# A change to a kernel

A Trainium2 kernel in raw Bass. Each change is traced through the code before it is run; then its result is given, and at the end why.

## The inputs

From the reference program:

~~~python
kernel_name = 'mk_gnn_resnorm_d4_gnn_r64_5759e9'
~~~

The reference program's inputs, by name, type and shape:

~~~text
x: float32 [100000, 32]
src: int32 [25000]
dst: int32 [25000]
edge_attr3_2x32: float32 [25000, 2, 32]
edge_attr_3: float32 [25000, 3]
edge_attr_32: float32 [25000, 32]
edge_weight: float32 [25000]
L0_gnn_w1: float32 [1, 64]
L0_gnn_b1: float32 [64]
L0_gnn_w2: float32 [64, 384]
L0_gnn_b2: float32 [384]
L2_gnn_W1: float32 [96, 64]
L2_gnn_b1: float32 [64]
L2_gnn_W2: float32 [64, 32]
L2_gnn_b2: float32 [32]
L3_gnn_W1: float32 [32, 32]
L3_gnn_b1: float32 [32]
L3_gnn_W2s: float32 [32, 64]
L3_gnn_b2s: float32 [64]
L3_gnn_W2d: float32 [32, 64]
L3_gnn_b2d: float32 [64]
L3_gnn_attn: float32 [1, 2, 32]
~~~

## The kernel

This version passes the check below. Parts that the changes do not touch are left out, as marked.

~~~python
from contextlib import ExitStack
from functools import partial
from math import pi, sqrt
import concourse.bass as bass
from concourse import mybir
N_NODES, FEAT = 100000, 32
N_EDGES = 25000
P = 128
T = -(-N_EDGES // P)
E_PAD = P * T
FULL = N_EDGES // T
EVEN = FULL // 16 * 16
# ... lines 13 to 17 left out
SKIP = 1 << 20
HID0, PATHS = 64, 384
HEADS, HF = 2, 64
EPS = 1e-5
BIG = 1e38
ONE_VAR, ONE_EPS = 1 / 1.5625, EPS / 1.5625
# ... lines 24 to 29 stand in the diff
FEW2 = 24
FEWEST2 = 22
FIRST_OUT = [12, 24, 36]
TOP = -(-T // 8) * 8
SLOTS = 2
WINDOWS = [(0, 56, 24), (56, 56, 24), (112, 56, 24), (168, 28, 16)]
# ... lines 36 to 81 left out
def gnn_kernel(nc, x, src, dst, r_feat, rel, turned_attr, edge_weight, w1, b1, w2, b2,
               mlp_weights, g_w1, g_b1, g_w2s, g_b2s, g_w2d, g_b2d, attn, out):
    f32, i32, f16 = mybir.dt.float32, mybir.dt.int32, mybir.dt.float16
    ALU, ACT, AX = mybir.AluOpType, mybir.ActivationFunctionType, mybir.AxisListType.X
    with ExitStack() as ctx:
        def sb(name, shape, dt=f32):
            return ctx.enter_context(nc.sbuf_tensor(name, shape, dt))
# ... lines 89 to 98 left out
        A_dst = sb("A_dst", [P, T, FEAT])
        joined_words = sb("joined", [P, T * (HF + 1)])
# ... lines 101 to 103 left out
        joined = joined_words[:, T:].rearrange("p (t f) -> p t f", f=HF)
        J_src, J_dst = joined[:, :, 0:FEAT], joined[:, :, FEAT:HF]
# ... lines 106 to 111 left out
        work = sb("work", [P, T, HF])
# ... lines 113 to 116 left out
        def carver(of):
            at = [0]
            def carve(parts, *dims, dt=f32):
# ... lines 120 to 126 left out
                if dt is not f32:
# ... lines 128 to 166 left out
        ident = sb("ident", [P, P])
# ... lines 168 to 170 left out
        diag = sb("diag", [P, P])
        slot_key, slot_ones = diag[:, 0:FEW], diag[:, FEW:2 * FEW]
# ... lines 173 to 176 left out
        end_col = sb("end_col", [P, 32])
        w2_rows = sb("w2fold", [P, PATHS])
        w2fold = w2_rows[0:HID0 + 1, :]
        w1col = sb("w1col", [HID0 + 1, 1])
        b1col = sb("b1col", [HID0 + 1, 1])
# ... lines 182 to 190 stand in the diff
        nodes_w = sb("nodes_w", [P, 2 * P])
        nodes_t = sb("nodes_t", [P, P])
        zero_hot = sb("zero_hot", [P, P], f16)
        near_masks = sb("near_masks", [P, 6 * P], mybir.dt.uint8)
        far_masks = nodes_t[:].bitcast(mybir.dt.uint8)
        all_banks = ctx.enter_context(nc.psum_tensor("bank", [P, 8, 512], f32))
        banks = [all_banks[:, b, :] for b in range(8)]
# ... lines 198 to 201 left out
        pool_seq, consts_ready, dve_seq = sem("pool_seq"), sem("consts_ready"), sem("dve_seq")
# ... lines 203 to 238 left out
        cleared = sem("cleared")
# ... lines 240 to 243 left out
        a_act, a_used = sem("a_act"), sem("a_used")
# ... lines 245 to 248 left out
        res_mm, res_used = sem("res_mm"), sem("res_used")
# ... lines 250 to 253 left out
        prod_used, node_seq, a_weighed = sem("prod_used"), sem("node_seq"), sem("a_weighed")
        a_leaky = sem("a_leaky")
        final_ready, scattered = sem("final_ready"), sem("scattered")
        run_ready, first_sums = sem("run_ready"), sem("first_sums")
        cv = carver(msg_words[:, 0:T * FEAT])
        hi_hot = cv(P, HIST_SLOTS * 2, HI, dt=f16)
        rel_t = cv(P, T, 3)
        cv = carver(A_sum[:].rearrange("p t f -> p (t f)"))
        lo_hot = cv(P, HIST_SLOTS * 2, P, dt=f16)
        lo_far = cv(P, HIST_SLOTS, P, dt=f16)
        cv = carver(work_flat)
# ... lines 265 to 275 left out
        cv = carver(A_sum[:].rearrange("p t f -> p (t f)"))
        x_out = cv(P, XP_SLOTS, D_ROWS, FEAT + 1)
        cv = carver(work_flat)
# ... lines 279 to 283 left out
        cv = carver(A_sum[:].rearrange("p t f -> p (t f)"))
        keys, top, top_i = cv(P, 3, T), cv(P, 3, TOP), cv(P, 3, TOP, dt=i32)
        kept, run, before, run_end, spare = cv(P, T), cv(P, T), cv(P, T), cv(P, T), cv(P, TOP)
        flag = cv(P, TOP)
        short_row_i = dst_f[:].bitcast(i32)
        cv = carver(A_sum[:, 2 * FEW:T, :].rearrange("p t f -> p (t f)"))
# ... lines 290 to 292 left out
        cv = carver(tmp_flat)
# ... lines 294 to 317 left out
        cv = carver(A_sum[:, 0:2 * GATHER_CHUNK, :].rearrange("p t f -> p (t f)"))
# ... lines 319 to 322 left out
        cv = carver(work_flat)
# ... lines 324 to 328 left out
        cv = carver(work_flat[:, 3 * 1024 + T * FEAT:])
        piece_words.append(cv(P, PIECE_WORDS))
        piece_masks = [cv(P, PIECE_WORDS), cv(P, PIECE_WORDS)]
        piece_rows, piece_same = ([w.rearrange("p (f t) -> p f t", f=FEAT) for w in words]
                                  for words in (piece_words, piece_masks))
        turned_rows = tmp_flat
        cv = carver(tmp_flat)
# ... lines 336 to 342 stand in the diff
        sums_rows = run_rows.rearrange("p f t -> p t f")[:, 1:GATHER_CHUNK + 1, :]
        cv = carver(r3[:])
        quad_max, alpha = cv(P, SLOTS, 4, HEADS), cv(P, GATHER_CHUNK + ENDS, HEADS)
        cv = carver(dinv[:])
        win_to, win_tmp = cv(P, WINDOW, HEADS), cv(P, WINDOW, HEADS)
# ... lines 348 to 353 left out
        def pair(ap):
            return ap.rearrange("p a t -> p (a t)").rearrange("p (t h) -> p t h", h=HEADS)
        pair_a, pair_b = pair(small[:, 0:2, :]), pair(small[:, 2:4, :])
        pair_c, pair_d = pair(small2[:, 0:2, :]), pair(small2[:, 2:4, :])
        def bcast(ap, n):
            return ap.unsqueeze(len(ap.shape)).to_broadcast(list(ap.shape) + [n])
        def mid(ap, n):
            return ap.unsqueeze(1).to_broadcast([ap.shape[0], n, ap.shape[1]])
        main = "(p t) -> p t"
        main3 = "(p t) f -> p t f"
        def pipeline(eng, *steps, after={}, loop=False, head=0):
            lag = len(steps) - 1
            def turn(i, parity):
                for k, step in enumerate(steps):
                    if step is None or isinstance(i, int) and not 0 <= i - k < QUADS:
# ... lines 369 to 403 left out
        assert all(T + HF * a >= (FEAT + 1) * b for a, b in JOIN_PIECES[1:])
# ... lines 405 to 413 left out
        HOOKS = dict({f"move_{k}": k - STEPS for k in range(STEPS)}, soft_max=12, exp_scores=13, weights=13, exp_rows=14, normalise=15, turn=16, take_turned=17, product=18,
                     take_product=19, sums=20, add=21, square=22, variance=23, root=24, scale=25)
# ... lines 416 to 450 left out
        def node_rows(ap, c, parts):
            if parts == P:
                return ap[bass.ds(c * (P * D_ROWS), P * D_ROWS), :].rearrange("(p r) f -> p r f", p=P)
# ... lines 454 to 460 left out
        def _(sp):
# ... lines 462 to 479 left out
            sp.dma_start(wide[:, 0:T * FEAT], flat(A_dst[:])).then_inc(zeros_stored, 16)
            sp.dma_start(wide[:, T * FEAT:], A_dst[:, 0:T // FEAT + 1, :].rearrange("p t f -> p (t f)")[:, 0:T]).then_inc(zeros_stored, 16)
            for zeroed in (edge_sums, edge_sums2, tables[2]):
                sp.dma_start(zeroed.rearrange(main3, t=T), A_dst[:]).then_inc(zeros_stored, 16)
            sp.wait_ge(pads_ready, 3)
            row, col = "(a b) -> a b", "(a b) -> a b"
            for to, of in (
                (w2raw[0:HID0, :], w2), (w2raw[HID0:HID0 + 1, :], b2.rearrange(row, a=1)),
                (w1col[0:HID0, :], w1[0, :].rearrange(col, b=1)), (b1col[0:HID0, :], b1.rearrange(col, b=1)),
                (gw2[0:32, 0:HF], g_w2s), (gw2[0:32, HF:2 * HF], g_w2s), (gw2[32:64, HF:2 * HF], g_w2d),
# ... lines 490 to 496 stand in the diff
                sp.dma_start(to, of).then_inc(loaded_w, 16)
            def x_parts(c):
                return (P, D_ROWS) if c < D_CHUNKS else (TAIL_P, TAIL_ROWS)
            def load_x(c):
                parts, n_rows = x_parts(c)
# ... lines 502 to 563 left out
            exchange(3, A_dst)
# ... lines 565 to 568 left out
            exchange(4, A_dst, LAST_PIECES)
            edges = r_feat.rearrange("e h f -> e (h f)")
            def load_rf(q, slot, rest_row):
                sp.wait_ge(a_used, q + 1)
                for a, b in PIECES:
                    sp.dma_start(rf[a:b, slot], edges[a * T:b * T, :].rearrange("(p t) f -> p t f", t=T)
                                 [:, bass.ds(q * 4, 4), :]).then_inc(rf_in[slot], 16)
                sp.dma_start(rf[FULL:P, slot], edges[bass.ds(rest_row, 4), :].rearrange("(p t) f -> p t f", p=1)
# ... lines 577 to 590 left out
        def _(pool):
# ... lines 592 to 599 left out
            pool.memset(gw1[:], 0.0)
# ... lines 601 to 610 left out
            pool.memset(ident[:], 0.0).then_inc(pool_seq, 1)
            pool.wait_ge(pool_seq, 1)
            pool.affine_select(out=ident[:], in_=ident[:], compare_op=ALU.not_equal, fill=1.0, base=0,
# ... lines 614 to 628 left out
            def gather(column, of, idx, limit, done, columns=range(T), keep=None, cleared_tile=None):
                for t in columns:
                    if keep:
                        keep()
                    if cleared_tile is not None:
                        pause(cleared_tile)
                    pool.indirect_dma_start(
                        out=column(t), out_offset=None, in_=of,
                        in_offset=bass.IndirectOffsetOnAxis(ap=idx[:, t:t + 1], axis=0),
# ... lines 638 to 647 left out
            def gather_dst(columns, keep, cleared_tile=None):
                gather(lambda t: A_dst[:, t, :], x, dst_i, node_limit, lambda t: dst_rows[t // GATHER_CHUNK], columns,
# ... lines 650 to 658 left out
            gather(lambda t: pos_x[:, t:t + 1], pos_table, src_i, node_limit, lambda t: pos_rows, range(plain),
                   cleared_tile=gtmp[0:HF])
            for k in range(XP_SLOTS):
                pool.wait_ge(x_stored[k], 16 * len(range(k, D_CHUNKS + 1, XP_SLOTS)))
            gather(lambda t: src_wide[:, t, :], x_pos, src_i, node_limit, lambda t: src_rows[t // GATHER_CHUNK],
                   range(plain, T), cleared_tile=gtmp[0:HF])
            gather_dst(range(DST_FIRST * GATHER_CHUNK, T), None, gtmp[0:HF])
# ... lines 666 to 668 left out
            def short_columns(move, done, columns, keep=None):
                for t in columns:
                    if keep and keep(t):
                        pool.wait_ge(n_out, keep(t))
                    pause(gtmp[0:HF])
# ... lines 674 to 687 left out
            def second_columns(move):
                turns["second"] += 1
                for t in range(FEWEST2):
                    pause(gtmp[0:HF])
# ... lines 692 to 697 left out
            def take_short(column, of, idx):
                return lambda t: pool.indirect_dma_start(
                    out=column(t), out_offset=None, in_=of,
                    in_offset=bass.IndirectOffsetOnAxis(ap=idx[:, t:t + 1], axis=0),
                    bounds_check=edge_limit, oob_is_err=False)
            def put_short(of, idx, column):
                return lambda t: pool.indirect_dma_start(
                    out=of, out_offset=bass.IndirectOffsetOnAxis(ap=idx[:, t:t + 1], axis=0),
# ... lines 706 to 728 left out
            for k, of, order in zip((3, 4), compact, WINDOW_ORDER):
# ... lines 730 to 737 left out
                for i, w in enumerate(order):
# ... lines 739 to 742 left out
                    gather(lambda t: of[:, t, :], tables[k], pos_i, edge_limit, lambda t: here,
                           range(first, first + slots), cleared_tile=gtmp[0:HF])
            for i, c in enumerate(LAST_ORDER):
                pool.wait_ge(final_ready, i + 1)
                for t in range(T)[c] if isinstance(c, slice) else range(c * GATHER_CHUNK, (c + 1) * GATHER_CHUNK):
                    if i < 6:
                        pause(gtmp[0:HF])
                    pool.indirect_dma_start(
                        out=out, out_offset=bass.IndirectOffsetOnAxis(ap=out_i[:, t:t + 1], axis=0),
                        in_=A_dst[:, t, :], in_offset=None, bounds_check=node_limit,
                        oob_is_err=False).then_inc(scattered, 16)
        @block.scalar
        def _(act):
            done = {"root": 0, "square": 0, "norm": 0}
            def next_root(scale, bias=None):
                done["root"] += 1
                act.wait_ge(var_ready, done["root"])
                nc.scalar.activation(std[:], stat[:], ACT.Sqrt, scale=scale,
                                     bias=bias[:] if bias else 0.0).then_inc(std_ready, 1)
            def norm_steps(of, squares=A_sum, order=range(CHUNKS), scale=1.0 / FEAT, bias=eps_t):
# ... lines 763 to 767 left out
                def take_root(i):
                    act.wait_ge(f_var, base + i + 1)
                    nc.scalar.activation(chunk(std, order[i]), chunk(stat, order[i]), ACT.Sqrt, scale=scale,
# ... lines 771 to 779 left out
            for i in range(T // GATHER_CHUNK):
                for k in range(HIST_UNITS):
                    slot = k % HIST_SLOTS
                    act.wait_ge(onehots_used, i * HIST_UNITS + (k + 1))
                    t = bass.ds(i * GATHER_CHUNK + (2 * k + 1), 1)
                    far = lo_far[:, slot, :]
                    nc.scalar.activation(far, iota16[:, 0:P], ACT.Abs, bias=minus_lo[:, t]).then_inc(lo_seq, 1)
                    act.wait_ge(lo_seq, i * HIST_UNITS + (k + 1))
                    nc.scalar.activation(lo_hot[:, 2 * slot + 1, :], far, ACT.Relu, scale=-1.0,
                                         bias=ones[:, 0:1]).then_inc(lo_ready, 1)
            def copy_x(c):
# ... lines 791 to 798 left out
                nc.scalar.copy(to[:, :, FEAT], node_pos[0:parts, c * D_ROWS:c * D_ROWS + n_rows])
                nc.scalar.copy(to[:, :, 0:FEAT], x_in[0:parts, c % X_SLOTS, 0:n_rows, :]).then_inc(x_copied, 1)
            act.wait_ge(ew_turned, 1)
            nc.scalar.copy(ew_rows[:, 0, :], banks[0][:, 0:P])
            nc.scalar.copy(ew_rows[0:T - P, 1, :], banks[1][0:T - P, 0:P]).then_inc(ew_copied, 1)
# ... lines 804 to 806 left out
            def load_ew(q):
                act.dma_start(ew_all[:, q % EW_SLOTS, :], ew_turned_rows[4 * q:4 * q + 4, :].rearrange("t p -> (t p)")
                              .partition_broadcast(HID0 + 1)).then_inc(ew_in[q % EW_SLOTS], 16)
# ... lines 810 to 822 left out
            for u in range(T // 2):
# ... lines 824 to 827 left out
                nc.scalar.activation(hidT[:, u % PAIRS_DEEP, :], ew_all[:, q % EW_SLOTS, slot * 2 * P:(slot + 1) * 2 * P], ACT.Relu,
                                     bias=b1col[:], scale=w1col[:]).then_inc(hid_ready, 1)
# ... lines 830 to 834 left out
            square, take_root = norm_steps(A_dst, scale=ONE_VAR / FEAT, bias=one_eps)
# ... lines 836 to 843 left out
            nc.scalar.copy(msg_wide[:, FEW:T, 0:FEAT], same[:, 0:1].unsqueeze(2).to_broadcast([P, T - FEW, FEAT])).then_inc(msg_cleared, 1)
# ... lines 845 to 849 left out
            def bring_rows(c, j, s, nr):
# ... lines 851 to 854 left out
                nc.scalar.copy(n_xT[:, s, 0:width], banks[s][:, 0:width]).then_inc(n_xt, 1)
            def take_products(i, c, j, s, nr):
# ... lines 857 to 863 left out
                nc.scalar.copy(n_o[0:parts, slot, r:r + nr, :].rearrange("p r f -> p (r f)"),
                               node_products(i, 1)[0:parts, 0:n]).then_inc(n_bank, 1)
            def node_norms(c):
# ... lines 867 to 869 left out
                def node_root(k, scale, eps):
                    act.wait_ge(n_var, c * 2 + k)
                    nc.scalar.activation(dev, var, ACT.Sqrt, scale=scale, bias=eps[0:parts]).then_inc(n_std, 1)
# ... lines 873 to 906 left out
            norm(A_dst, A_msg)
# ... lines 908 to 913 left out
            def copy_turned(q, slot):
                act.wait_ge(e_turned, q + (1 + SLOTS))
                act.wait_ge(e_h, q + 1)
                nc.scalar.copy(catT[:, slot, :], banks[slot][:, 0:PAIR]).then_inc(e_catT, 1)
# ... lines 918 to 922 left out
            def take_values(q, slot):
# ... lines 924 to 926 left out
                if k == 0:
                    if i >= SLOTS:
                        act.wait_ge(maxima_taken, i - SLOTS + 1)
                    nc.scalar.copy(piece_same[i % SLOTS][:, :, 1:1 + at.stop - at.start], mid(same_pen[:, at], FEAT))
                nc.scalar.copy(piece_rows[i % SLOTS][:, :, 1 + k:5 + k],
                               banks[4 + slot][:, 0:P].rearrange("p (t f) -> p f t", f=FEAT)).then_inc(e_vused, 1)
            square, take_root = norm_steps(A_dst, A_msg, LAST_PIECES)
# ... lines 934 to 947 left out
            act.sem_inc(a_act, SLOTS)
            act.sem_inc(res_used, SLOTS)
            act.wait_ge(table_stored, 16 * parts_until(4))
            def copy_turned3(q, slot):
                act.wait_ge(a_turned, q + (1 + SLOTS))
                act.wait_ge(a_mm, q + 1)
                nc.scalar.copy(catT3[:, slot, :], banks[slot][0:HF, :]).then_inc(a_catT, 1)
# ... lines 955 to 965 stand in the diff
            def exp_scores(c):
                act.wait_ge(exp_req, c + 1)
                at = slice(weights_until(c - 1), weights_until(c))
                nc.scalar.activation(pair_c[:, at, :], pair_c[:, at, :], ACT.Exp).then_inc(exp_done, 1)
            def exp_last_scores():
# ... lines 971 to 977 left out
            def take_turned(width, n):
                act.wait_ge(msg_turned, n)
                if width > 512:
                    nc.scalar.copy(msgT[:, 512:width], banks[7][:, 0:width - 512])
                width = min(width, 512)
                nc.scalar.copy(msgT[:, 0:width], banks[6][:, 0:width]).then_inc(msg_T, 1)
            def take_product(columns, n):
# ... lines 985 to 987 left out
                if to.shape[1] > 512:
                    nc.scalar.copy(to[:, 512:], banks[7][:, 0:to.shape[1] - 512])
                nc.scalar.copy(to[:, 0:width], banks[6][:, 0:width]).then_inc(msg_out, 1)
            def take_sums(c):
# ... lines 992 to 998 left out
                nc.scalar.copy(run_same[:, :, 1:], mid(same[:, columns_of(c)], FEAT))
                nc.scalar.copy(sums_rows[:, 16:], banks[7][:, 0:MSG - 512].rearrange("p (t f) -> p t f", f=FEAT))
                nc.scalar.copy(sums_rows[:, 0:16], banks[6][:].rearrange("p (t f) -> p t f", f=FEAT)).then_inc(msg_out, 1)
# ... lines 1002 to 1004 left out
            square, take_root = norm_steps(A_dst, A_msg, LAST_ORDER)
# ... lines 1006 to 1045 left out
        def _(pe):
            def turn(out_ap, in_ap, n):
                return nc.tensor.transpose(out_ap, in_ap, ident[0:n, 0:n])
            seams = {"n": 0}
            def seam(width):
                seams["n"] += 1
                pe.wait_ge(ends_ready, 3 + seams["n"])
                turn(banks[6][0:width, 0:P], end_col[:, 0:width], P).then_inc(ends_turned, 1)
# ... lines 1054 to 1089 left out
            for k in range(2):
                pe.wait_ge(ends_ready, k + 1)
                nc.tensor.matmul(banks[6 + k][0:32, 0:P], ones[:], diag[:], start=True, stop=True).then_inc(ends_turned, 1)
            pe.wait_ge(ends_ready, 3)
            turn(banks[6][0:1, 0:P], end_col[:, 0:1], P).then_inc(ends_turned, 1)
# ... lines 1095 to 1150 left out
            for window, chunks in enumerate(NODE_CHUNKS):
# ... lines 1152 to 1154 left out
                if window == 0:
                    pe.wait_ge(count_ready, 2)
                    turn(banks[6][0:1, 0:P], end_col[:, 0:1], P).then_inc(count_turned, 1)
# ... lines 1158 to 1189 left out
            def turn_cat3(q, slot):
                pe.wait_ge(a_cat, window_place(1, q))
                pe.wait_ge(a_catT, q + 1)
                for j in range(4):
                    last = turn(banks[slot][0:HF, j * P:(j + 1) * P], joined[:, 4 * q + j, :], P)
                last.then_inc(a_turned, 1)
            def project(q, slot):
                pe.wait_ge(a_catT, q + (1 + SLOTS))
                pe.wait_ge(a_act, q + 1)
                pe.wait_ge(a_used, q + 1)
                for j in range(4):
                    last = nc.tensor.matmul(banks[2 + slot][:, j * P:(j + 1) * P],
                                            cat3_rows[:, slot, j * P:(j + 1) * P], gw2_rows[:], start=True, stop=True)
# ... lines 1203 to 1209 stand in the diff
                pe.wait_ge(msg_ready, n)
                if n > 1:
                    pe.wait_ge(msg_out, n - 1)
                for k in range(n_quads):
                    t = first_column + 4 * k
# ... lines 1215 to 1217 left out
            def message_product(n_quads, n):
                pe.wait_ge(msg_T, n)
                for k in range(n_quads):
                    last = nc.tensor.matmul(banks[6 + k // 4][:, k % 4 * P:(k % 4 + 1) * P],
                                            msgT[:, k * P:(k + 1) * P], gw1[:], start=True, stop=True)
# ... lines 1223 to 1241 left out
        def _(v):
            ends_reg = []
            count = {"norm": 0, "seq": 0, "root": 0, "square": 0, "ends": 0, "turned": 0, "carry": 0}
            def step(ins):
                count["seq"] += 1
                ins.then_inc(dve_seq, 1)
                v.wait_ge(dve_seq, count["seq"])
            def done(ins, s, n):
                ins.then_inc(s, 1)
                v.wait_ge(s, n)
            def tt(o, a, b, op):
                return v.tensor_tensor(out=o, in0=a, in1=b, op=op)
            def ts(o, a, s1, op0, s2=None, op1=None):
                if op1 is None:
                    return v.tensor_scalar(o, a, s1, None, op0)
                return v.tensor_scalar(o, a, s1, s2, op0, op1)
            def stt(o, a, s, b, op0, op1):
                return v.scalar_tensor_tensor(out=o, in0=a, scalar=s, in1=b, op0=op0, op1=op1)
            def total(o, a, op=ALU.add):
                return v.tensor_reduce(out=o, in_=a, axis=AX, op=op)
# ... lines 1262 to 1266 left out
            def norm_steps(a, make, finish, squares=A_sum, order=range(CHUNKS), centered=False):
                base = count["norm"]
                count["norm"] += len(order)
                def center(i):
# ... lines 1271 to 1275 left out
                    step(total(chunk(stat, c), chunk(a, c)))
                    step(ts(chunk(stat, c), chunk(stat, c), -1.0 / FEAT, ALU.mult))
                    tt(chunk(a, c), chunk(a, c), bcast(chunk(stat, c), FEAT), ALU.add).then_inc(f_centered, 1)
                def variance(i):
                    c = order[i]
                    v.wait_ge(f_squared, base + i + 1)
                    total(chunk(stat, c), chunk(squares, c)).then_inc(f_var, 1)
                def scale(i):
# ... lines 1284 to 1286 left out
                    finish(c, tt(chunk(a, c), chunk(a, c), bcast(chunk(std, c), FEAT), ALU.mult))
                return center, variance, scale
            def norm(a, make, finish, centered=False):
                in_turn(*norm_steps(a, make, finish, centered=centered))
            def seam(to, width, state_row, carry_row, mask, op0, op1, first, back=False, columns=None):
                e = 0 if back else to.shape[1] - 1
                count["ends"] += 1
                done(v.tensor_copy(end_col[:, 0:width], to[:, e, :]), ends_ready, count["ends"])
# ... lines 1295 to 1313 left out
                def add_carry_few(at):
                    by_mask = carried[:, :, w]
                    step(tt(by_mask, bcast(mask[:, at], width), mid(carry[:, w], ENDS), op0))
# ... lines 1317 to 1339 left out
            def spread(to, of, tmp, seams_passed=0):
                step(tt(tmp[:], of[:], bcast(is_last[:], of.shape[2]), ALU.mult))
# ... lines 1342 to 1345 left out
            v.memset(A_dst[:], 0.0).then_inc(gather_ok, 1)
# ... lines 1347 to 1358 left out
            for i in range(T // GATHER_CHUNK):
                for k in range(HIST_UNITS):
                    slot = k % HIST_SLOTS
                    v.wait_ge(onehots_used, i * HIST_UNITS + (k + 1))
                    t = [bass.ds(i * GATHER_CHUNK + (2 * k + j), 1) for j in range(2)]
# ... lines 1364 to 1377 left out
            for h, at in enumerate(halves):
                step(tt(pos_run[:, at], pos_run[:, at], banks[4 + h][:, 0:HI // 2], ALU.subtract))
# ... lines 1380 to 1399 left out
            for k, e in enumerate((T - 1, 0)):
                count["ends"] += 1
                done(ts(diag[:], ident[:], dst_f[:, e:e + 1], ALU.mult), ends_ready, count["ends"])
# ... lines 1403 to 1412 left out
            total(end_col[:, 2:3], in_first[:])
            step(total(end_col[:, 3:4], in_final[:]))
            count["ends"] += 1
            done(tt(end_col[:, 0:1], end_col[:, 2:3], end_col[:, 3:4], ALU.max), ends_ready, count["ends"])
            v.wait_ge(ends_turned, count["ends"])
            step(total(end_col[0:1, 1:2], banks[6][0:1, 0:P], ALU.max))
            step(v.tensor_copy(n_ends[:], end_col[0:1, 1:2]))
# ... lines 1420 to 1428 left out
            step(total(most_edges[:], std[:], ALU.max))
            v.wait_ge(loaded_edges, 96)
            step(tt(rel_sq, rel_t, rel_t, ALU.mult))
            root(total(stat[:], rel_sq))
# ... lines 1433 to 1443 left out
            ts(fold[:, 1, :, 1, :], uv(three[:, :, 2]), NORM1 * K2, ALU.mult)
            both = w2fold[:, 256:384].rearrange("p (u k v) -> p u k v", u=8, k=2)
            ts(both[:, :, 1, :], uv(three[:, :, 1]), NORM1 * K1, ALU.mult)
            step(ts(both[:, :, 0, :], uv(three[:, :, 2]), -NORM1 * K2 / 3, ALU.mult))
            step(stt(both[:, :, 0, :], uv(three[:, :, 0]), NORM1 * Y0 / sqrt(3), both[:, :, 0, :], ALU.mult, ALU.add))
# ... lines 1449 to 1456 stand in the diff
                ins = v.memset(nodes_t[q, q], 1.0 / FEAT)
            step(ins)
            step(tt(nodes_w[:, 0:P], ident[:], nodes_t[:], ALU.subtract))
            done(tt(nodes_t[:], ident[:], gw1[:], ALU.add), weights_folded, 1)
            v.wait_ge(cw_done, 1)
# ... lines 1462 to 1472 stand in the diff
                        ins = ts(gw1[q, q], gw1[q, q], end_col[q, 0:1], ALU.add)
                    step(ins)
            step(total(end_col[:, 0:1], gb1[:]))
            step(ts(end_col[:, 0:1], end_col[:, 0:1], -1.0 / FEAT, ALU.mult))
            step(ts(gb1c[:], gb1[:], end_col[:, 0:1], ALU.add))
# ... lines 1478 to 1481 left out
            def make_short():
# ... lines 1483 to 1498 left out
                step(total(carry[:, 0:1], run, ALU.max))
# ... lines 1500 to 1505 left out
                step(tt(key[0], key[0], spare[:, 0:T], ALU.subtract))
# ... lines 1507 to 1518 left out
                step(tt(keys, keys, mid(kept, 3), ALU.mult))
# ... lines 1520 to 1525 left out
                step(total(spare[:, 0:1], kept))
                done(tt(spare[:, 0:1], spare[:, 0:1], carry[:, 0:1], ALU.max), count_ready, 1)
                v.wait_ge(count_turned, 1)
                step(total(spare[0:1, 8:10], banks[6][0:1, 0:2 * P].rearrange("p (a b) -> p a b", a=2), ALU.max))
# ... lines 1530 to 1578 left out
            for c in range(CHUNKS):
# ... lines 1580 to 1584 left out
                def n_rows(k):
                    return bcast(unit[:, cols, k:k + 3], 8)
# ... lines 1587 to 1594 left out
                step(total(ff[:, :, 8:16], a4))
                step(tt(crossed, n_rows(1), f_rows(2), ALU.mult))
                step(tt(a4r, n_rows(2), f_rows(1), ALU.mult))
                step(tt(crossed, crossed, a4r, ALU.subtract))
                for i in range(GATHER_CHUNK // 4):
                    for slot in range(SLOTS):
# ... lines 1601 to 1605 left out
                        at, two = bass.ds(t_in, 2), all_banks[:, first_bank:first_bank + 2, :]
# ... lines 1607 to 1610 left out
                        for j in range(2):
                            rows_j = g5_words[:, bass.ds(t_in + j, 1), 0:48].rearrange("p a (i b) -> p (a i) b", b=16)
# ... lines 1613 to 1617 left out
                    for slot in range(SLOTS):
                        v.wait_ge(radial_used, i * 2 + (c * GATHER_CHUNK // 2 + slot + 1 + PAIRS_DEEP))
                        at, mine = bass.ds(i * 4 + 2 * slot, 2), prod[:, 2 * slot:2 * slot + 2, :]
                        total(path_sums[:, at, :], mine.rearrange("p j (a b) -> p j a b", b=16)).then_inc(prod_used, 1)
# ... lines 1622 to 1624 left out
                step(tt(a4, n_first, bcast(path_sums[:, :, 8:16], 3), ALU.mult))
# ... lines 1626 to 1633 left out
            def first_table(c, ins):
                step(ins)
                v.tensor_copy(chunk(tmp_wide, c)[:, :, FEAT].bitcast(i32), chunk(short_row_i, c))
                tt(chunk(tmp_wide, c)[:, :, 0:FEAT], chunk(A_dst, c), bcast(chunk(dinv, c), FEAT), ALU.mult
                   ).then_inc(table_ready, 1)
            def make_windows():
# ... lines 1640 to 1643 left out
                step(tt(win_column, win_column, win_rank, ALU.subtract))
# ... lines 1645 to 1647 left out
                for bit in range(SHIFT_BITS):
# ... lines 1649 to 1652 left out
                    step(tt(win_row, win_row, win_moved, ALU.subtract))
# ... lines 1654 to 1667 left out
            def center_sources():
                step(total(source_var, A_src[:]))
                step(ts(source_var, source_var, -1.0 / FEAT, ALU.mult))
                count["square"] += 1
                done(tt(A_src[:], A_src[:], bcast(source_var, FEAT), ALU.add), centered, count["square"])
            def add_layer0(c):
# ... lines 1674 to 1678 left out
                return tt(chunk(A_dst, c), chunk(A_dst, c), chunk(A_sum, c), ALU.add)
            norm(A_dst, add_layer0, first_table)
            v.wait_ge(squared, count["square"])
            done(total(source_var, source_squares), source_ready, 1)
# ... lines 1683 to 1685 left out
            def node_chunk(c):
# ... lines 1687 to 1704 left out
                nroot(1, total(var, q))
                nstep(tt(o, o, bcast(r, FEAT), ALU.mult))
                for rows in halves:
                    tt(o[:, rows, :], o[:, rows, :], mid(gb1c[0:parts], n_rows // 2), ALU.add).then_inc(n_z, 1)
                v.wait_ge(n_zsq, 2 * c + 1)
                total(var[:, halves[0]], q[:, halves[0], :])
                v.wait_ge(n_zsq, 2 * c + 2)
                nroot(2, total(var[:, halves[1]], q[:, halves[1], :]))
                assert n_in[0] == NODE_STEPS
                done(tt(o, o, bcast(r, FEAT), ALU.mult), n_out, c + 1)
# ... lines 1715 to 1718 left out
            def first_hop(width):
                a_sum, by = A_sum[:, 0:width, :], bcast(dinv_short[:, 0:width], FEAT)
# ... lines 1721 to 1727 left out
            def take_count():
                v.wait_ge(count_turned, 2)
                step(total(end_col[0:1, 1:2], banks[6][0:1, 0:P], ALU.max))
# ... lines 1731 to 1800 left out
            def second_hop(width, to_table):
                acc, by = A_tmp[:, 0:width, :], bcast(dinv2[:, 0:width], FEAT)
# ... lines 1803 to 1813 left out
            def third_hop(width):
                acc, msg, by = A_tmp[:, 0:width, :], A_msg[:, 0:width, :], bcast(dinv2[:, 0:width], FEAT)
# ... lines 1816 to 1826 left out
            with v.If(n > FEW):
                first_hop(T)
                step(v.memset(stat[:], 1.0))
                done(v.memset(end_col[:, 0:1], float(T)), count_ready, 2)
# ... lines 1831 to 1842 left out
            root(v.tensor_copy(n_short2[:], end_col[0:1, 1:2]))
# ... lines 1844 to 1870 left out
            for c in range(CHUNKS):
                v.wait_ge(sums_in[c], 16)
                last = stt(chunk(A_dst, c), chunk(A_msg, c), 0.25, chunk(A_dst, c), ALU.mult, ALU.add)
# ... lines 1874 to 1889 left out
            def add_layer1(c):
                v.wait_ge(sums2_in[c], 16)
                return stt(chunk(A_dst, c), chunk(A_tmp, c), 0.25, chunk(A_dst, c), ALU.mult, ALU.add)
            in_turn(*norm_steps(A_dst, add_layer1, lambda c, ins: ins.then_inc(table_ready, 1), A_msg, centered=True))
            v.wait_ge(table_ready, parts_until(3))
            for a, b in JOIN_PIECES:
                step(tt(J_src[:, a:b, :], A_src[:, a:b, :], bcast(r1[:, a:b], FEAT), ALU.mult))
            spread(J_dst, A_dst, A_msg)
# ... lines 1898 to 1903 left out
            def quad(a, q):
                return a[:, bass.ds(q * 4, 4), :]
            def move_window(layer, w, k):
# ... lines 1907 to 1917 left out
                if k == len(moves):
                    all_of = slice(base, base + width)
                    done(v.copy_predicated(J_src[:, all_of, :], bcast(masks[0][:, here, :], FEAT), rows[:, all_of, :]),
# ... lines 1921 to 1924 left out
                step(v.copy_predicated(to[:, base + shift:base + shift + n, :][:, ::-1, :],
                                       bcast(masks[shift][:, here, ::-1], FEAT), rows[:, base:base + n, :][:, ::-1, :]))
# ... lines 1927 to 1929 left out
            def scale_sources(c):
                v.wait_ge(e_turned, SLOTS + min(END_QUADS + (c + 1) * CHUNK_QUADS, QUADS))
                step(tt(chunk(J_src, c), chunk(J_src, c), bcast(chunk(r3, c), FEAT), ALU.mult))
            def take_maxima(i):
# ... lines 1934 to 1940 left out
                done(tt(J_dst[:, at, :], piece_rows[slot].rearrange("p f t -> p t f")[:, 1:n + 1, :], mid(mb2, n), ALU.add),
                     maxima_taken, i + 1)
            def join_ends():
                last = slice(T - ENDS, T)
                step(tt(carried[:], bcast(joined_pen[:], FEAT), mid(J_dst[:, T - ENDS - 1, :], ENDS), ALU.add))
# ... lines 1946 to 1952 left out
            def add_layer2(c):
                step(tt(chunk(A_msg, c), chunk(J_dst, c), chunk(A_dst, c), ALU.max))
                return tt(chunk(A_dst, c), chunk(A_dst, c), chunk(A_msg, c), ALU.add)
            center, variance, scale = norm_steps(A_dst, add_layer2, lambda c, ins: ins.then_inc(table_ready, 1),
# ... lines 1957 to 1960 left out
            with v.If(ends_reg[0] > ENDS):
# ... lines 1962 to 1975 left out
                in_turn(center, variance, scale, parts=len(LAST_PIECES))
                v.sem_inc(dve_seq, seq_after - count["seq"])
            count.update(before_it)
            with v.Else():
# ... lines 1980 to 1982 left out
                for c in range(CHUNKS - 1):
# ... lines 1984 to 1986 left out
                    after.setdefault(7 * c + 15, []).append(lambda c=c: scale(c))
# ... lines 1988 to 1999 left out
                for i in (CHUNKS - 1, CHUNKS):
                    variance(i)
                    scale(i)
# ... lines 2003 to 2007 left out
            spread(J_dst, A_dst, spare_rows, count["carry"])
            v.memset(run_words, 0.0)
            v.memset(run_mask, 0.0)
            step(v.memset(cat3_rows[HF:P], 0.0))
            step(v.memset(cat3_rows[HF:HF + 1], 1.0))
            v.sem_inc(run_ready, 1)
            v.sem_inc(a_used, SLOTS)
            def score(q, slot):
                v.wait_ge(a_act, q + (1 + SLOTS))
# ... lines 2017 to 2029 stand in the diff
                    last = v.tensor_tensor_scan(out=to[:, lo:hi, h], data0=mask[:, lo:hi], data1=of[:, lo:hi, h],
                                                initial=so_far, op0=op0, op1=op1)
                step(last)
            def backward(to, of, lo, hi):
                tmp = win_tmp[:, 0:hi - lo, :]
                step(tt(tmp, of[:, lo:hi, :], bcast(is_last[:, lo:hi], HEADS), ALU.mult))
                for h in range(HEADS):
# ... lines 2037 to 2039 left out
            def heads(rows):
                return rows.rearrange("p t (h f) -> p t h f", h=HEADS)
            def weigh(rows, by):
                tt(heads(rows), heads(rows), bcast(by, FEAT), ALU.mult).then_inc(w_ready, 1)
            def normalise(rows, columns, sums_to, n):
                v.wait_ge(w_exp, n)
                step(total(sums_to, heads(rows)))
                step(v.reciprocal(sums_to, sums_to))
                step(tt(heads(rows), heads(rows), bcast(sums_to, FEAT), ALU.mult))
                tt(A_msg[:, columns, :], rows[:, :, 0:FEAT], rows[:, :, FEAT:HF], ALU.add).then_inc(msg_ready, 1)
# ... lines 2050 to 2067 left out
            def soft_max(c):
                done_until, until = maxima_until(c - 1), maxima_until(c)
                v.wait_ge(a_used, until // 4 + SLOTS)
                forward(pair_b, pair_a, same_pen, done_until, until, ALU.add, ALU.max, -BIG)
                lo, hi = weights_until(c - 1), weights_until(c)
                backward(win_to[:, 0:until - lo, :], pair_b, lo, until)
                tt(pair_c[:, lo:hi, :], pair_a[:, lo:hi, :], win_to[:, 0:hi - lo, :], ALU.subtract).then_inc(exp_req, 1)
            def weights(c):
# ... lines 2076 to 2086 left out
            def ends_spread(of, first_last):
# ... lines 2088 to 2090 left out
                both = win_to[:, 0:2 * ENDS + n, :]
                seam(both, HEADS, 4, 5, in_final[:, T - 2 * ENDS - n:T], ALU.mult, ALU.add, 0.0, back=True,
                     columns=slice(ENDS + n, 2 * ENDS + n))
                return both
            def last_weights():
                first_last = weights_until(EARLY - 1)
                v.wait_ge(a_used, QUADS + SLOTS)
                forward(pair_b, pair_a, same_pen, maxima_until(EARLY - 1), T, ALU.add, ALU.max, -BIG)
                seam(pair_b, HEADS, 2, 3, in_first_pen, ALU.add, ALU.max, -BIG, columns=slice(0, ENDS))
                of_all = ends_spread(pair_b, first_last)
                tt(pair_c[:, 0:ENDS, :], pair_a[:, 0:ENDS, :], of_all[:, 0:ENDS, :], ALU.subtract)
                tt(pair_c[:, first_last:T, :], pair_a[:, first_last:T, :], of_all[:, 2 * ENDS:, :],
                   ALU.subtract).then_inc(exp_req, 1)
# ... lines 2104 to 2106 left out
                seam(pair_d, HEADS, 0, 1, in_first, ALU.mult, ALU.add, 0.0, columns=slice(0, ENDS))
# ... lines 2108 to 2116 left out
            center, variance, scale = norm_steps(
                A_dst, lambda c: tt(chunk(A_dst, c), chunk(A_dst, c), sums_rows if c in by_chunk else chunk(J_dst, c), ALU.add),
# ... lines 2119 to 2122 left out
            with v.If(long_reg > ENDS):
# ... lines 2124 to 2127 left out
                v.wait_ge(a_used, QUADS + SLOTS)
                step(scan(pair_b, pair_a, same_pen, ALU.add, ALU.max, -BIG))
                seam(pair_b, HEADS, 2, 3, in_first_pen, ALU.add, ALU.max, -BIG, columns=slice(0, T))
                def spread_all(to, of, tmp):
                    step(tt(tmp[:], of[:], bcast(is_last[:], HEADS), ALU.mult))
                    step(scan(to, tmp, not_last, ALU.mult, ALU.add, 0.0, back=True))
                    seam(to, HEADS, 4, 5, in_final, ALU.mult, ALU.add, 0.0, back=True, columns=slice(0, T))
                spread_all(pair_c, pair_b, pair_d)
                done(tt(pair_c, pair_a, pair_c, ALU.subtract), exp_req, 1)
                v.wait_ge(exp_done, 1)
                step(scan(pair_b, pair_c, same, ALU.mult, ALU.add, 0.0))
                seam(pair_b, HEADS, 0, 1, in_first, ALU.mult, ALU.add, 0.0, columns=slice(0, T))
                spread_all(pair_a, pair_b, pair_d)
                step(ts(pair_a, pair_a, 1e-9, ALU.max))
                step(v.reciprocal(pair_a, pair_a))
                step(tt(pair_c, pair_c, pair_a, ALU.mult))
# ... lines 2144 to 2157 left out
                in_turn(center, variance, scale, parts=len(LAST_ORDER))
            count.update(before_it)
            with v.Else():
                bring_window(1, 0)
                after, late = in_time([
                    *((f"move_{k}", lambda c, k=k: move_window(1, [at[0] for at in WINDOWS].index(c * GATHER_CHUNK), k),
                       [WINDOWS[w][0] // GATHER_CHUNK for w in WINDOW_ORDER[1][1:]]) for k in range(STEPS)),
                    ("soft_max", soft_max, early), ("weights", weights, early),
                    ("normalise", lambda c: normalise(work[:, columns_of(c), :], columns_of(c), alpha[:, 0:GATHER_CHUNK, :], c + 1), early),
                    ("sums", add_up_chunk, early),
                    ("add", center, early), ("variance", variance, early), ("scale", scale, early)])
# ... lines 2169 to 2182 left out
                for i in (CHUNKS - 1, CHUNKS):
                    variance(i)
                    scale(i)
# ... lines 2186 to 2220 left out
~~~

## The check

Each version is built for the chip and then run in the instruction-level simulator with its race detector on. The run must end, and the outputs must be finite and agree with the reference within bounds. A version can fail by a data race, a semaphore race, a deadlock, NaN or inf, wrong values, a read of memory that it has not written, or a refusal by the build. The simulator fills memory that was never written with NaN and refuses most reads of bytes that still belong to an earlier tile.

## Change 1, to the kernel above

~~~diff
--- before.py
+++ after.py
@@ -24,6 +24,8 @@
 TWO_VAR, TWO_EPS = (1.5625 + EPS) / 1.5625, EPS ** 2 / 1.5625
 THREE_VAR, THREE_EPS = (6.25 + 1.5625 * EPS + EPS ** 2) / 6.25, EPS ** 3 / 6.25
 NEG_SLOPE = 0.2
+LINEAR, BENT = (1 + NEG_SLOPE) / 2, (1 - NEG_SLOPE) / 2
+RES = FEAT + HEADS
 ENDS = 8
 FEW = 64
 FEWEST = 60
@@ -182,9 +184,10 @@
         gw2_rows = sb("gw2", [P, 2 * HF])
         gw2 = gw2_rows[0:HF + 1, :]
         gtmp = sb("gtmp", [HF + 1, HF])
-        attn_rep = sb("attn_rep", [P, HF])
+        attn_words = sb("attn_rep", [P, HF + HEADS])
+        attn_rep = attn_words[:].rearrange("p (h f) -> p h f", h=HEADS)
         gw1 = sb("gw1", [P, P])
-        gw3_rows = sb("gw3", [P, FEAT])
+        gw3_rows = sb("gw3", [P, RES])
         gw3 = gw3_rows[0:HF + 1, :]
         gb1 = sb("gb1", [P, FEAT])
         gb1c = sb("gb1c", [P, FEAT])
@@ -336,7 +339,8 @@
         cat3_rows = cv(P, SLOTS, 4 * P)
         catT3 = cat3_rows[0:HF]
         rf = cv(P, SLOTS, 4, HF)
-        leaky = cv(P, SLOTS, 4, HF)
+        bent_words = cv(P, SLOTS * 4 * HEADS, FEAT + 1)
+        bent = bent_words.rearrange("p (s t h) f -> p s t h f", s=SLOTS, t=4)
         first_rows, msgT = cv(P, ENDS, HF), cv(P, GATHER_CHUNK * FEAT)
         run_words, run_mask = cv(P, FEAT * (GATHER_CHUNK + 1)), cv(P, FEAT * (GATHER_CHUNK + 1))
         run_rows, run_same = (a.rearrange("p (f t) -> p f t", f=FEAT) for a in (run_words, run_mask))
@@ -490,7 +494,7 @@
                 (gw2[HF:HF + 1, 0:HF], g_b2s.rearrange(row, a=1)),
                 (gw2[HF:HF + 1, HF:2 * HF], g_b2s.rearrange(row, a=1)),
                 (gtmp[HF:HF + 1, :], g_b2d.rearrange(row, a=1)),
-                (attn_rep[:], attn[0].rearrange("h f -> (h f)").partition_broadcast(P)),
+                (attn_rep[:, :, 0:FEAT], attn[0].partition_broadcast(P)),
                 (gb1[:], g_b1.partition_broadcast(P)),
                 *((gw1[32 * k:32 * k + 32, 32 * k:32 * k + 32], g_w1) for k in range(4)),
             ):
@@ -955,11 +959,12 @@
             def slope(q, slot):
                 act.wait_ge(a_mm, q + (1 + SLOTS))
                 act.wait_ge(a_used, q + 1)
-                nc.scalar.activation(leaky[:, slot], banks[2 + slot][:].rearrange("p (t g) -> p t g", t=4)
-                                     [:, :, HF:2 * HF], ACT.Copy, scale=NEG_SLOPE).then_inc(a_act, 1)
+                nc.scalar.activation(bent[:, slot, :, :, 0:FEAT], banks[2 + slot][:].rearrange(
+                    "p (t w h f) -> p t w h f", t=4, w=2, h=HEADS)[:, :, 1], ACT.Abs, scale=BENT)
                 act.wait_ge(res_mm, q + (1 + SLOTS))
-                nc.scalar.copy(A_dst[:, bass.ds(q * 4, 4), :], banks[4 + slot][:, 0:P].rearrange("p (t f) -> p t f", f=FEAT)
-                               ).then_inc(res_used, 1)
+                both = banks[4 + slot][:, 0:4 * RES].rearrange("p (t f) -> p t f", f=RES)
+                nc.scalar.copy(bent[:, slot, :, :, FEAT], both[:, :, FEAT:RES]).then_inc(a_act, 1)
+                nc.scalar.copy(A_dst[:, bass.ds(q * 4, 4), :], both[:, :, 0:FEAT]).then_inc(res_used, 1)
             def exp_all():
                 act.wait_ge(exp_req, 1)
                 nc.scalar.activation(small2[:, 0:2, :], small2[:, 0:2, :], ACT.Exp).then_inc(exp_done, 1)
@@ -1203,7 +1208,7 @@
                 last.then_inc(a_mm, 1)
                 pe.wait_ge(res_used, q + 1)
                 for j in range(4):
-                    last = nc.tensor.matmul(banks[4 + slot][:, j * FEAT:(j + 1) * FEAT],
+                    last = nc.tensor.matmul(banks[4 + slot][:, j * RES:(j + 1) * RES],
                                             cat3_rows[:, slot, j * P:(j + 1) * P], gw3_rows[:], start=True, stop=True)
                 last.then_inc(res_mm, 1)
             def turn_messages(first_column, n_quads, n):
@@ -1449,8 +1454,14 @@
             step(tt(gw2[HF:HF + 1, HF:2 * HF], gw2[HF:HF + 1, HF:2 * HF], gtmp[HF:HF + 1, :], ALU.add))
             d = slice(32, 64)
             step(v.memset(gw3_rows[:], 0.0))
-            tt(gw3[d, :], gw1[d, d], ident[d, d], ALU.add)
-            v.tensor_copy(gw3[HF:HF + 1, :], gb1[HF:HF + 1, :])
+            tt(gw3[d, 0:FEAT], gw1[d, d], ident[d, d], ALU.add)
+            v.tensor_copy(gw3[HF:HF + 1, 0:FEAT], gb1[HF:HF + 1, :])
+            v.memset(attn_rep[:, :, FEAT:], 1.0)
+            weights = diag[0:HF + 1, 0:HF].rearrange("p (h f) -> p h f", h=HEADS)
+            step(tt(weights, gw2[:, HF:2 * HF].rearrange("p (h f) -> p h f", h=HEADS),
+                    attn_rep[0:HF + 1, :, 0:FEAT], ALU.mult))
+            step(total(end_col[0:HF + 1, 0:HEADS], weights))
+            ts(gw3[:, FEAT:RES], end_col[0:HF + 1, 0:HEADS], LINEAR, ALU.mult)
             step(v.memset(nodes_t[:], 0.0))
             for k in range(4):
                 q = slice(32 * k, 32 * k + 32)
@@ -1462,11 +1473,11 @@
             done(v.tensor_copy(nodes_t[:], banks[4][:, 0:P]), weights_folded, 2)
             v.wait_ge(cw_done, 2)
             step(v.tensor_copy(nodes_w[:, P:2 * P], banks[5][:, 0:P]))
-            for w, n in ((gw1, P), (gw3, HF + 1)):
-                step(total(end_col[0:n, 0:1], w[0:n, :]))
+            for w, n in ((gw1[:], P), (gw3[:, 0:FEAT], HF + 1)):
+                step(total(end_col[0:n, 0:1], w))
                 step(ts(end_col[0:n, 0:1], end_col[0:n, 0:1], -1.0 / FEAT, ALU.mult))
-                if w is gw3:
-                    step(ts(gw3[:], gw3[:], end_col[0:n, 0:1], ALU.add))
+                if n == HF + 1:
+                    step(ts(w, w, end_col[0:n, 0:1], ALU.add))
                 else:
                     for k in range(4):
                         q = slice(32 * k, 32 * k + 32)
@@ -2017,13 +2028,12 @@
                 v.wait_ge(rf_in[slot], (q - slot) // SLOTS * 48 + 48)
                 en_rf = quad(work, q)
                 tt(en_rf, banks[2 + slot][:].rearrange("p (t g) -> p t g", t=4)[:, :, 0:HF], rf[:, slot], ALU.mult)
-                done(tt(leaky[:, slot], banks[2 + slot][:].rearrange("p (t g) -> p t g", t=4)[:, :, HF:2 * HF],
-                        leaky[:, slot], ALU.max), a_leaky, q + 1)
                 en_rf = en_rf.rearrange("p t (h f) -> p t h f", h=HEADS)
+                weighed = bent[:, slot].rearrange("p t h f -> p t (h f)")
+                done(tt(weighed, weighed, mid(attn_words[:], 4), ALU.mult), a_weighed, q + 1)
                 total(quad_max[:, slot], en_rf, ALU.max)
-                done(tt(leaky[:, slot], leaky[:, slot], mid(attn_rep[:], 4), ALU.mult), a_weighed, q + 1)
-                tt(en_rf, en_rf, bcast(quad_max[:, slot], FEAT), ALU.subtract)
-                total(quad(pair_a, q), leaky[:, slot].rearrange("p t (h f) -> p t h f", h=HEADS)).then_inc(a_used, 1)
+                done(total(quad(pair_a, q), bent[:, slot]), a_leaky, q + 1)
+                tt(en_rf, en_rf, bcast(quad_max[:, slot], FEAT), ALU.subtract).then_inc(a_used, 1)
             def forward(to, of, mask, lo, hi, op0, op1, first):
                 for h in range(HEADS):
                     so_far = to[:, lo - 1, h:h + 1] if lo else first
~~~

### Trace

1. The diff, in order.
   - Constants: `LINEAR` = 0.6, `BENT` = 0.4, `RES` = 32 + 2 = 34.
   - `attn_words` becomes [P, 66], viewed as `attn_rep` [P, 2, 33]; `gw3_rows` becomes [P, 34].
   - In the `tmp_flat` carve, `leaky` (512 words) gives way to `bent_words` [P, 16, 33] (528 words).
   - The `attn` DMA now targets `attn_rep[:, :, 0:FEAT]`.
   - `slope` on ScalarE writes `bent`, waits on `res_mm` before its `a_act` increment, and reads bank 4+slot twice.
   - The residual matmul writes 34 columns per j into bank 4+slot.
   - The weight fold adds a memset of `attn_rep`, a product in `diag`, a sum in `end_col`, and `gw3[:, 32:34]`.
   - The centering loop is restricted to `gw3[:, 0:FEAT]`.
   - `score` on VectorE drops the max step and moves the increments of `a_weighed`, `a_leaky` and `a_used`.

2. Arithmetic. Leaky relu with slope 0.2 is 0.6x + 0.4|x|: for x = 1 it gives 1.0, for x = -1 it gives -0.2. `ACT.Abs, scale=BENT` gives |0.4x| = 0.4|x|. The linear part is 0.6·sum(attn·x), with x = cat·`gw2[:, 64:128]`. The fold multiplies those columns by attn per head, sums over f and scales by `LINEAR`, so the two new `gw3` columns give exactly that from the same `cat3_rows`. The column at f = 32 is multiplied by the memset 1.0 in `attn_words`, and the sum over 33 joins both parts. The identity holds.

3. Is the bias in the linear part? `step(tt(gw2[HF:HF + 1, HF:2 * HF], ... gtmp ...))` completes before the fold, so row 64 already carries both biases. `weights` covers rows 0:65 and `gw3` row 64 receives its share. Rows 65 to 127 of `gw3_rows` keep the 0.0 of the stepped memset. Covered.

4. Does the later centering damage the new columns? The loop pair is `(gw3[:, 0:FEAT], HF + 1)`; the total spans 32 columns and `ts(w, w, ...)` writes only those. The `n == HF + 1` test is 65 against 128 for `gw1[:]`, so each branch is taken by the right operand. `end_col[0:65, 0:1]` is overwritten only after the `ts` that read it, with stepped instructions between. Columns 32 and 33 survive.

5. Fold ordering on VectorE. The Trainium skill warns that a same-engine read after write needs a semaphore.
   - `attn_rep[:, :, 0:FEAT]` comes from a DMA on `loaded_w`; the previous lines already read `gtmp`, `gw1` and `gb1`, and the last two are loaded after `attn` in the list. The wait itself is left out.
   - `v.memset(attn_rep[:, :, FEAT:], 1.0)` writes bytes that the product does not read.
   - The product is stepped before the sum, the sum before `ts(gw3[:, FEAT:RES], ...)`.
   - That `ts` is followed by `step(v.memset(nodes_t[:], 0.0))`, whose increment follows it on a strict FIFO engine, and `gw3` is read only later.
   Shapes: `weights` [65, 2, 32], sum [65, 2], destination [65, 2]. All start at partition 0, so no operands lie in different quadrants.

6. Is `diag` free as scratch? It was read by PE in the two matmuls that increment `ends_turned`. VectorE then waits `ends_turned` for count 3, through `v.wait_ge(ends_turned, count["ends"])`, before reading bank 6; PE's transpose that raises it to 3 comes after both matmuls. So those reads have finished. `weights` occupies `diag[0:65, 0:64]`, which is also `slot_key`. The lines that write `slot_key` are left out; the code that handles short rows begins at `make_short`, after the fold. No printed line fills it earlier. `end_col` was last read by that same waited transpose, and its next PE reader is behind `ends_ready`, later.

7. Does the local name `weights` collide? The later `def weights(c)` in the same function rebinds it before the list of hooks uses it. Harmless.

8. Space in `tmp_flat`: 1024 (`cat3_rows`) + 512 (`rf`) + 528 + 512 (`first_rows`) + 28·32 = 896 (`msgT`) + 2·928 (`run_words`, `run_mask`) = 5328 words. T = 196, and `turned_rows = tmp_flat` with T·32 = 6272 suggests room. The fixed tensors grow by 8 bytes each. The new `bent` shifts only names carved after it, under their own names.

9. `bent` shapes. "(s t h) f" with s = 2, t = 4 gives h = 2. The Abs input is bank 2+slot as (t 4, w 2, h 2, f 32) taken at w = 1, columns 64 to 127 of each 128: [P, 4, 2, 32], matching the output with steps 66, 33, 1. The copy into `[:, slot, :, :, FEAT]` is [P, 4, 2] from `both[:, :, 32:34]`. `weighed` merges to [P, 4, 66], and `mid(attn_words[:], 4)` is [P, 4, 66]. Every one of the 66 words per t is written before the read. ScalarE reads PSUM and writes SBUF fp32, both legal; the Trainium skill's ScalarE page lists abs as filler in every table set.

10. PSUM extent. For j = 0 the residual writes columns 0 to 33, for j = 3 columns 102 to 135; 136 of 512, one bank. Each matmul has `start=True`, nothing accumulates, so clearing the bank's bits is harmless. `both` reads 0:136, exactly the written range.

11. Can moving `a_act` behind `res_mm` close a cycle? Project 0 passes `a_act` ≥ 1 and `res_used` ≥ 1 from the initial `SLOTS` = 2, then issues both groups. Slope 0 waits `a_mm` ≥ 3 and `res_mm` ≥ 3, then raises `a_act` to 3 and `res_used` to 3. Project 2 waits `a_act` ≥ 3, `a_used` ≥ 3 and `res_used` ≥ 3, all from trip 0. In general project q needs slope and score q - 2, slope q needs project q, and score q needs slope q. The last quad, 48, needs only 46. The graph runs forward.

12. Does `a_act` still cover the Abs write and the bank 2 read? It sits on the second ScalarE instruction; ScalarE is strict FIFO, so it fires after the Abs. Score q waits `a_act` q + 3 before reading bank 2+slot, so ScalarE and VectorE do not meet there. PE rewrites bank 2 after `a_used`. Bank 4+slot is rewritten after `res_used`, on the last of the two reads.

13. `score` with q = 0: `en_rf` is written, `weighed` in place increments `a_weighed` to 1 and VectorE waits for 1, which covers `en_rf` too. Then `quad_max` reads `en_rf`, and the sum into `pair_a` reads the finished `weighed`. `done(..., a_leaky, 1)` covers `quad_max` and `pair_a`. The subtraction then uses both and increments `a_used` to 3. At q = 1 and q = 48 the counts are 2 and 49, one increment each. The removed max step took its `a_leaky` wait with it, and the `a_weighed` wait now stands in its place.

14. Reuse of `bent`: slope 2 waits `a_used` ≥ 3, after score 0's sum has completed. `rf` reload waits the same count, after its only read. Later readers of `pair_a` and `work` behind `a_used` find both written.

15. Weighing: no printed access is unordered, unwritten or misshapen. The riskiest new access is the `diag` scratch over `slot_key`, closed for PE by the `ends_turned` wait and otherwise dependent on left-out lines; next is the moved `a_act`, closed by the initial `SLOTS` credits. The forecast is that the version passes.

Verdict before the run: it passes the check (chance of passing: 85 in 100).

### Result

The version passed the check. It also gave the right result on a Trainium2 chip.

## Why change 1 passed

A near version failed with a data race:

~~~text
RaceCondition: Single-core race (core 0)
WRITE(gtmp) without proper synchronization with prior op WRITE(gtmp) which is Pool instruction #173, but this WRITE is only synchronized with Pool instructions through #32.
Prior Instruction I-726 :  PL Memset out=[dt.float32@gtmp_set:[[64, 64], [1, 64]]] mode=Const constant=0  update:S[cleared]++1
Current Instruction I-12309 : DVE TensorTensor out=[dt.float32@gtmp_set:[[64, 65], [1, 64]]] in=[dt.float32@gw2_set+64:[[128, 65], [1, 64]], dt.float32@attn_rep_set:[[66, 65], [33, 2], [1, 32]]] op=AluOpType.mult  update:S[dve_seq]++1
~~~

From that version to this one:

~~~diff
--- before.py
+++ after.py
@@ -960,7 +960,6 @@
                 act.wait_ge(a_mm, q + (1 + SLOTS))
                 act.wait_ge(a_used, q + 1)
-                for h in range(HEADS):
-                    nc.scalar.activation(bent[:, slot, :, h, 0:FEAT], banks[2 + slot][:].rearrange("p (t g) -> p t g", t=4)
-                                         [:, :, HF + FEAT * h:HF + FEAT * (h + 1)], ACT.Abs, scale=BENT)
+                nc.scalar.activation(bent[:, slot, :, :, 0:FEAT], banks[2 + slot][:].rearrange(
+                    "p (t w h f) -> p t w h f", t=4, w=2, h=HEADS)[:, :, 1], ACT.Abs, scale=BENT)
                 act.wait_ge(res_mm, q + (1 + SLOTS))
                 both = banks[4 + slot][:, 0:4 * RES].rearrange("p (t f) -> p t f", f=RES)
@@ -1459,7 +1458,8 @@
             v.tensor_copy(gw3[HF:HF + 1, 0:FEAT], gb1[HF:HF + 1, :])
             v.memset(attn_rep[:, :, FEAT:], 1.0)
-            step(tt(gtmp[:].rearrange("p (h f) -> p h f", h=HEADS), gw2[:, HF:2 * HF].rearrange("p (h f) -> p h f", h=HEADS),
+            weights = diag[0:HF + 1, 0:HF].rearrange("p (h f) -> p h f", h=HEADS)
+            step(tt(weights, gw2[:, HF:2 * HF].rearrange("p (h f) -> p h f", h=HEADS),
                     attn_rep[0:HF + 1, :, 0:FEAT], ALU.mult))
-            step(total(end_col[0:HF + 1, 0:HEADS], gtmp[:].rearrange("p (h f) -> p h f", h=HEADS)))
+            step(total(end_col[0:HF + 1, 0:HEADS], weights))
             ts(gw3[:, FEAT:RES], end_col[0:HF + 1, 0:HEADS], LINEAR, ALU.mult)
             step(v.memset(nodes_t[:], 0.0))
~~~

The riskiest place is the scratch for the fold of `attn` into `gw3`: it must be memory that no other engine may still be writing or reading. This version takes `weights = diag[0:HF + 1, 0:HF]`. The printed PE readers of `diag` are the two matmuls that raise `ends_turned`; VectorE has already passed `v.wait_ge(ends_turned, count["ends"])` at count 3, before the fold, so both have completed. The writers of the alias `slot_key` are left out; the pass is the evidence there.

The near version put the product in `gtmp`. Pool writes that tile: its gathers pass `cleared_tile=gtmp[0:HF]`, and the message names I-726, a Pool Memset on 64 partitions of `gtmp` that raises `cleared`. The VectorE product I-12309 writes 65 partitions of it, yet was synchronised with Pool only through instruction #32, while the memset is #173. Two engines' writes to the same bytes had no order. The two lines that replace `gtmp` with `weights` remove that pair.

The deciding rule is the message's: a write must be synchronised with an earlier write by another engine. The Trainium skill agrees that engines run in parallel and meet only through semaphores.

The trace in hindsight. Step 6 decided it, by closing `diag` against PE with the `ends_turned` wait. One phrase there is false: "`end_col` was last read by that same waited transpose". A later printed reader is VectorE's `step(v.tensor_copy(n_ends[:], end_col[0:1, 1:2]))`, which is stepped, so that read breaks nothing. Step 13 has another: after naming `quad_max` and `pair_a` it says "The subtraction then uses both", but the subtraction reads `en_rf` and `quad_max` and not `pair_a`; the `a_leaky` wait still orders what it reads. The trace never asked why `gtmp` would be unsafe scratch.

Step 5 left the `loaded_w` wait to unprinted lines, step 6 the writers of `slot_key`, and step 8 took the size of `tmp_flat` from a hint. The pass settles these for the check, and the chip's right result supports them. The sums recount: 5328 words, 136 columns, counts 2 and 49 at q = 1 and q = 48.

To carry over. When a change borrows an existing tile as scratch, list every engine that writes or reads that tile, including tiles handed to helpers as arguments, and find the wait that orders each with the new write.
